# A change to a kernel

A Trainium2 kernel in raw Bass. Each change is traced through the code before it is run; then its result is given, and at the end why.

## The inputs

From the reference program:

~~~python
kernel_name = 'mk_cond_seq_d2_seqx_r2_1e7950'
~~~

The reference program's inputs, by name, type and shape:

~~~text
x: float32 [32, 128, 512]
cond_2048: float32 [32, 1024]
mask_BxS_ff1: float32 [32, 128]
mask_BxSx1_fk1: float32 [32, 128, 1]
L0_cond_norm_w: float32 [512]
L0_cond_norm_b: float32 [512]
L0_cond_q_w: float32 [512, 512]
L0_cond_q_b: float32 [512]
L0_cond_k_w: float32 [512, 512]
L0_cond_k_b: float32 [512]
L0_cond_v_w: float32 [512, 512]
L0_cond_v_b: float32 [512]
L0_cond_emb_w: float32 [1024, 1024]
L0_cond_emb_b: float32 [1024]
L0_cond_sb_norm_w: float32 [512]
L0_cond_sb_norm_b: float32 [512]
L0_cond_out_w: float32 [512, 512]
L0_cond_out_b: float32 [512]
L1_cond_ln_w: float32 [512]
L1_cond_ln_b: float32 [512]
L1_cond_Wq: float32 [512, 512]
L1_cond_bq: float32 [512]
L1_cond_Wk: float32 [512, 512]
L1_cond_bk: float32 [512]
L1_cond_Wv: float32 [512, 512]
L1_cond_bv: float32 [512]
L1_cond_W_emb: float32 [1024, 1024]
L1_cond_b_emb: float32 [1024]
L1_cond_ln2_w: float32 [512]
L1_cond_ln2_b: float32 [512]
L1_cond_W_out: float32 [512, 512]
L1_cond_b_out: float32 [512]
~~~

## The kernel

This version passes the check below. Parts that the changes do not touch are left out, as marked.

~~~python
from contextlib import ExitStack
import concourse.bass as bass
from concourse import mybir
F32 = mybir.dt.float32
F32R = mybir.dt.float32r
ALU = mybir.AluOpType
ACT = mybir.ActivationFunctionType
AX = mybir.AxisListType
P = 128
GROUP = 2
EPS = 1e-5
MASKED = -1000000.0
# ... lines 13 to 31 left out
def build(nc, t, out):
    B, T, D = t["x"].shape
    TE = t["cond_2048"].shape[1]
    C = D // P
    KE = TE // P
    N = GROUP * P
    G = B // GROUP
    assert T == P and B % (2 * GROUP) == 0 and 4 * B == P
    layers = [
        dict(H=16, nw=t["L0_cond_norm_w"], nb=t["L0_cond_norm_b"],
# ... lines 42 to 45 left out
        dict(H=8, nw=t["L1_cond_ln_w"], nb=t["L1_cond_ln_b"],
# ... lines 47 to 51 left out
    H0, H1 = layers[0]["H"], layers[1]["H"]
    DH0, DH1 = D // H0, D // H1
    HC0 = P // DH0
    WQ, WK, WV, WO = range(4)
    mask_bias = [nc.dram_tensor(f"mask_bias{l}", [B, P], F32, kind="Internal").ap() for l in range(2)]
    middle = nc.dram_tensor("between_layers", [B, T, D], F32, kind="Internal").ap()
    with ExitStack() as ctx:
# ... lines 59 to 69 left out
        place = [{j: j for j in range(4)}, {WK: WQ, WV: WK, WQ: WV, WO: WO}]
# ... lines 71 to 111 left out
        raw = [{j: [halves[1 + j][:, i] for i in range(2)] for j in (WQ, WK, WV)},
               {j: [halves[r][:, i] for i in range(2)] for j, r in ((WK, 1), (WV, 2), (WQ, 1), (WO, 3))}]
        raw[0][WO] = [q_t[:, 1, :].rearrange("p (c n) -> p c n", c=C // 2), v_s[:, 1]]
        cond_rows = v_s[0:B, 0].rearrange("p a b -> p (a b)")
        tanh_rows = z_s[0:B].rearrange("p a n -> p (a n)")
        silu_rows = yn[0:B].rearrange("p a n -> p (a n)")
        mask_rows = [z_a[0:B, l * P:(l + 1) * P] for l in range(2)]
        mask_tmp = [z_a[0:B, 2 * P:4 * P], th[0:B, 0:2 * P]]
        emb_rooms = room[:, 1:3, :].rearrange("p r (k n) -> p (r k) n", k=2)
        emb_prob = prob[:].rearrange("p a h n -> p (a h n)").rearrange("p (k n) -> p k n", k=4)
        emb_w = [[emb_prob[:, k] for k in range(4)] + [emb_rooms[:, k] for k in range(4)],
                 [emb_rooms[:, k % 4] for k in range(KE)]]
# ... lines 124 to 136 stand in the diff
        k_tok = [per_seq[:, b, :] for b in range(GROUP)]
        q_feat = [per_seq[:, GROUP + b, :] for b in range(GROUP)]
        kv_blocks = [per_seq[:, 2 * GROUP + b, :] for b in range(GROUP)]
        k_max = sb("k_max", [P, 2, 2 * GROUP])
        k_sum = sb("k_sum", [P, 2, 2, 2 * GROUP])
        k_rec = sb("k_rec", [P, 2, 2, 2 * GROUP])
        q_max = sb("q_max", [P, H1])
        q_sum = sb("q_sum", [P, H1])
        q_rec = sb("q_rec", [P, 2, GROUP, H1])
        rec0 = sb("rec0", [P, 2, H0])
        once = sem("once")
# ... lines 148 to 150 left out
        mask_in, mask_cut, mask_saved, mask_pe, mask_ready = (
# ... lines 152 to 161 left out
        TURN = {(0, WQ): 1, (0, WK): 2, (0, WV): 3, (1, WK): 4, (1, WV): 5, (1, WQ): 6}
# ... lines 163 to 169 left out
        s = stages("stats aggr rstd_a rstd_b neg_mean xn_full xn_turned xt_high xt_low "
                   "ka_pe kb_pe ka_out kb_out v_pe v_add v_mask mask_now qk_pe pv "
                   "y_norm stats2 aggr2 rstd2_a rstd2_b neg_mean2 yn_full h_pe z_a_full z_full tanh_full s_full "
                   "s_high s_low o_pe o_out res_full y_pe")
# ... lines 174 to 213 left out
        def _(sp):
# ... lines 215 to 245 left out
            def load_mask(f, b):
                sp.wait_ge(mask_saved, 16)
                sp.wait_ge(*done(s["masked3"], f + (b - 2)))
                at = f + b
                row = mask_bias[0][at.const:at.const + 1, :] if at.reg is None else mask_bias[0][bass.ds(at.value(), 1), :]
                sp.dma_start(mask_row[:, b, :], row.broadcast_to([P, P])).then_inc(s["mask_row_in"][b].sem, 16)
# ... lines 252 to 258 left out
            def load_back(l, k, b):
                sp.wait_ge(*landed(s["stored"], k + (-GROUP), b))
                sp.dma_start(x_res[:, b, :], sequence(src[l], k + (b - B * l))).then_inc(s["res_in"][b].sem, 16)
            def store(l, at, b, buf=x_out):
                sp.wait_ge(*done(s["o_out"], at))
                sp.dma_start(sequence(dst[l], at + (-B * l)), buf[:, b, :]).then_inc(s["stored"][b].sem, 16)
            def start():
                load_front(0, pair(0))
                load_norm(0)
                load_weight(0, WQ)
                load_weight(0, WK)
                load_wide(0, WV, VALUE_BIAS[0])
                load_col(0, QB, WQ, par_in[0])
# ... lines 272 to 277 left out
                load_wide(0, WO, OUT_BIAS[0])
# ... lines 279 to 281 left out
                load_weight(0, WO)
                load_emb(0, range(4))
                for j in (WQ, WK):
# ... lines 285 to 288 left out
                sp.dma_start(mask_bias[0], mask_tmp[0][:, P:2 * P]).then_inc(mask_saved, 16)
                for b in range(GROUP):
                    load_mask(pair(0), b)
                load_norm(1)
                for i, name in ((W2, "w2"), (B2, "b2"), (KB, WK)):
                    load_col(1, i, name, par_in[1])
                load_wide(1, WQ, QUERY_BIAS)
                load_wide(1, WV, VALUE_BIAS[1])
                load_wide(1, WO, OUT_BIAS[1])
                sp.wait_ge(mask_cut, 4)
                sp.dma_start(mask_bias[1], mask_tmp[1][:, P:2 * P]).then_inc(mask_saved, 16)
                sp.wait_ge(bias_sum_pe, 3)
# ... lines 301 to 322 stand in the diff
                    load_weight(1, WV)
                if i == G - 2:
                    sp.wait_ge(mask_saved, 32)
                    load_mask_pair(n)
                    sp.wait_ge(bias_pe, TURN[1, WK])
                    sp.wait_ge(w_split[1][WK], 1)
# ... lines 329 to 351 stand in the diff
                    store(1, k + (b - GROUP), b)
                    load_back(1, k, b)
                for at, buf in ((k, x_out), (f, x_in)):
                    for b in range(GROUP):
                        store(1, at + b, b, buf)
            start()
            steps(sp, step0, (0,))
            loop(sp, step0, *LOOPS[0])
            steps(sp, step0, (G - 3, G - 2))
            steps(sp, step_mixed, (G - 1,))
            steps(sp, step1, (G, G + 1))
# ... lines 363 to 369 left out
        def _(pool):
# ... lines 371 to 392 left out
            def norm1(n, b):
                pool.wait_ge(*landed(s["x_in_full"], n, b))
                rsqrt_norm(b, 0, "aggr", "rstd_a", "rstd_b", "neg_mean", "xn_full",
                           x_in[:, b, :], xn[:, b, :], n + b, "xn_turned")
# ... lines 397 to 409 left out
            def add_shift(k, b):
                pool.wait_ge(*done(s["z_a_full"], k + b))
                pool.wait_ge(*done(s["s_full"], k + (b - 2)))
                pool.tensor_tensor(chunks(z_s[:, b, :]), chunks(z_a[:]), film_of(0, 1, k + b), ALU.add
                                   ).then_inc(s["z_full"].sem, 1)
            def residual(l, k, b, buf=x_res):
                if buf is x_res:
                    pool.wait_ge(*landed(s["res_in"], k, b))
                else:
                    pool.wait_ge(*done(s["xn_full"], k + b))
                    pool.wait_ge(*done(s["stats"], k + b))
                pool.tensor_tensor(buf[:, b, :], buf[:, b, :], wide[:, OUT_BIAS[l], :], ALU.add
                                   ).then_inc(s["res_full"].sem, 1)
            def start():
                for b in range(GROUP):
                    norm1(pair(0), b)
                for b in range(GROUP):
                    norm1(pair(1), b)
                pool.wait_ge(mask_ready, 1)
# ... lines 429 to 453 stand in the diff
                residual(1, k, 0)
                norm1(n, 1)
                norm2(k, 0)
                v_mask(f, slot, 0)
                norm2(k, 1)
                residual(1, k, 1)
                v_mask(f, slot, 1)
            def drain(k, f):
                residual(1, k, 0)
                norm2(k, 0)
                v_mask(f, 1, 0)
                norm2(k, 1)
                residual(1, k, 1)
                v_mask(f, 1, 1)
                residual(1, f, 0, x_in)
                residual(1, f, 1, x_in)
# ... lines 470 to 480 left out
        def _(act):
            act.wait_ge(consts, 1)
            def high_part(l, j, some=range(C)):
                act.wait_ge(w_in[l][j], 32)
                act.wait_ge(norm_in[l], 16 * 2)
                if l == 1:
                    act.wait_ge(*done(s[{WK: "pb_pe", WV: "kb_pe", WQ: "v_pe", WO: "o_pe"}[j]], LAST0))
                for c in some:
                    a = raw[l][j][c // 2][:, c % 2]
                    if j == WO:
# ... lines 491 to 500 left out
            def xt_high(n, slot, b):
                act.wait_ge(*done(s["xn_turned"], n + b))
                act.activation(xt_hi[:, slot, :, b * P:(b + 1) * P], chunks(bank[FIRST["X"][b]][:]), ACT.Copy
                               ).then_inc(s["xt_high"].sem, 1)
            def q_out(f, slot, pair):
                act.wait_ge(*done(s["pa_pe" if pair == 0 else "pb_pe"], f))
                act.wait_ge(*done(s["qk_pe"], f + (-GROUP - 1)))
                from_bank = bank[FIRST["Q"][pair]][:].rearrange("p (c n) -> p c n", c=2)
# ... lines 509 to 513 left out
            def k_out(f, slot, pair):
                act.wait_ge(*done(s["ka_pe" if pair == 0 else "kb_pe"], f))
                act.wait_ge(*done(s["qk_pe"], f + (-GROUP - 1)))
                from_bank = bank[FIRST["K"][pair]][:].rearrange("p (c n) -> p c n", c=2)
# ... lines 518 to 522 left out
            def exps(k, b, some):
                act.wait_ge(*done(s["rec"], k + (b - 2)))
                for g in some:
                    act.wait_ge(*done(s[f"neg{g}"], k + b))
                    for c in range(C):
                        i, h = C * g + c, HC0 * c + g
                        last = act.activation(prob[:, b, i, :], prob[:, b, i, :], ACT.Exp, bias=neg_max[:, b, i:i + 1],
                                              accum_out=row_sum[:, b, h:h + 1])
                    last.then_inc(s[f"exp{g}"].sem, 1)
            def prob_turned(k, b, some):
                act.wait_ge(*done(s["pv"], k + (b - 1)))
                for g in some:
                    act.wait_ge(*done(s[f"pt_pe{g}"], k + b))
                    act.activation(prob_t[:, g, :], bank[FIRST["PT"][g % 2]][:], ACT.Copy).then_inc(s[f"pt_out{g}"].sem, 1)
            def y_t_out(k, b):
                act.wait_ge(*done(s["pv"], k + b))
                act.wait_ge(*done(s["y_pe"], k + (b - 1)))
                act.activation(y_t[:], bank[FIRST["PV"][b]][:], ACT.Copy).then_inc(s["pv_out"].sem, 1)
            def film1(k, b, bk=SECOND):
# ... lines 542 to 544 left out
                for c in range(C):
                    scale, shift = (film_ab[:, 1, i, c, at.const:at.const + 1] if at.reg is None
                                    else film_ab[:, 1, i, c, bass.ds(at.value(), 1)] for i in range(2))
                    last = act.activation(z_s[:, b, c * P:(c + 1) * P], bank[bk["H"][b]][:, c * P:(c + 1) * P],
                                          ACT.Identity, bias=shift, scale=scale)
                last.then_inc(s["z_full"].sem, 1)
            def tanh(k, b):
                act.wait_ge(*done(s["z_full"], k + b))
                act.wait_ge(*done(s["s_low"], k + (b - 1)))
                act.wait_ge(*done(s["s_high"], k + (b - 1)))
                act.activation(th[:], z_s[:, b, :], ACT.Tanh, scale=0.5).then_inc(s["tanh_full"].sem, 1)
            def s_high(k, b):
                act.wait_ge(*done(s["s_full"], k + b))
                act.wait_ge(*done(s["o_pe"], k + (b - 2)))
                act.activation(s_hi[:, b, :], s_s[:], ACT.Copy).then_inc(s["s_high"].sem, 1)
# ... lines 560 to 579 left out
            def start():
                f = pair(0)
                high_part(0, WQ, (0, 1))
                xt_high(f, 0, 0)
                high_part(0, WQ, (2, 3))
                xt_high(f, 0, 1)
                bias_part_out(0, WQ, 2)
                high_part(0, WK)
                act.wait_ge(bias_dve, 1)
                q_out(f, 0, 0)
                bias_part_out(0, WK, 3)
                high_part(0, WV)
                act.wait_ge(cond_in, 16)
                act.activation(tanh_rows, cond_rows, ACT.Tanh, scale=0.5).then_inc(cond_act, 1)
                q_out(f, 0, 1)
                bias_part_out(0, WV, 2)
                high_part(0, WO)
                act.wait_ge(bias_dve, 2)
                k_out(f, 0, 0)
                k_out(f, 0, 1)
# ... lines 600 to 610 stand in the diff
                q_out(f, slot, 0)
                prob_turned(k, 0, (0,))
# ... lines 613 to 618 stand in the diff
                prob_turned(k, 0, (3,))
                exps(k, 1, (1,))
                if i == G - 3:
                    bias_part_out(1, WK, 6)
                y_t_out(k, 0)
                k_out(f, slot, 0)
                prob_turned(k, 1, (0,))
                exps(k, 1, (2,))
                prob_turned(k, 1, (1,))
                exps(k, 1, (3,))
                k_out(f, slot, 1)
                if i == G - 2:
                    bias_part_out(1, WV, 6)
                    high_part(1, WK, (0, 1))
                prob_turned(k, 1, (2, 3))
# ... lines 634 to 656 stand in the diff
                exps(k, 1, (1,))
                bias_part_out(1, WQ, 1)
                y_t_out(k, 0)
                prob_turned(k, 1, (0,))
                exps(k, 1, (2,))
                prob_turned(k, 1, (1,))
                exps(k, 1, (3,))
# ... lines 664 to 672 stand in the diff
                q_exps(f, slot, 0)
                q_exps(f, slot, 1)
            def step1(i, n, f, k, late, slot):
                kt_out(k, 0)
                if i == G:
                    tanh(late + (-1), 1)
                qt_out(k, 0)
                kt_out(k, 1)
                if i != G:
                    q_exps(k, 1 - slot, 1)
                s_high(late + (-1), 1)
# ... lines 684 to 686 left out
                if i == G:
                    high_part(1, WO)
                    act.wait_ge(film_dve, 6)
                film1(k, 0)
                tanh(k, 0)
                q_exps(f, slot, 0)
                s_high(k, 0)
                film1(k, 1)
                xt_high(n, 1 - slot, 0)
                xt_high(n, 1 - slot, 1)
                tanh(k, 1)
            def drain(k, f):
# ... lines 699 to 702 left out
                s_high(k + (-GROUP), 1)
# ... lines 704 to 708 left out
                tanh(k, 0)
                kt_out(f, 0, DRAIN)
                kt_out(f, 1, DRAIN)
                s_high(k, 0)
                film1(k, 1)
                qt_out(f, 0, DRAIN)
                tanh(k, 1)
                q_exps(f, 1, 1)
                qt_out(f, 1, DRAIN)
                s_high(k, 1)
                for b in range(GROUP):
                    film1(f, b, DRAIN)
                    tanh(f, b)
                    s_high(f, b)
# ... lines 723 to 731 left out
        def _(dve):
# ... lines 733 to 743 left out
            def low_part(l, j, some=range(C)):
                for c in some:
                    dve.wait_ge(w_high[l][j], c + 1)
                    last = dve.scalar_tensor_tensor(out=lo[l][j][:, c], in0=raw[l][j][c // 2][:, c % 2],
                                                    scalar=0.5 if j == WO else col[:, l, NW, c:c + 1],
                                                    in1=hi[l][j][:, c].bitcast(F32), op0=ALU.mult, op1=ALU.subtract)
                if C - 1 in some:
                    last.then_inc(w_split[l][j], 1)
# ... lines 752 to 759 left out
            def embed_sum(l, part, b):
# ... lines 761 to 773 left out
            def film(l, b):
                per_col = lambda i: col[:, l, i, :].rearrange("p (c o) -> p c o", o=1).broadcast_to([P, C, B])
                scale, shift = (bank[b][:, i * C * B:(i + 1) * C * B].rearrange("p (c b) -> p c b", b=B) for i in range(2))
                dve.wait_ge(film_pe, l + 1)
                dve.wait_ge(par_in[l], PARS[l])
                for i, p in enumerate((W2, B2)):
                    dve.scalar_tensor_tensor(out=film_ab[:, l, i], in0=scale, scalar=1.0, in1=per_col(p),
                                             op0=ALU.add, op1=ALU.mult).then_inc(film_dve, 1)
                dve.wait_ge(film_dve, 3 * l + 2)
                dve.tensor_tensor(film_ab[:, l, 1], film_ab[:, l, 1], shift, ALU.add).then_inc(film_dve, 1)
# ... lines 784 to 790 left out
            def stats1(n, b):
                dve.wait_ge(*landed(s["x_in_full"], n, b))
                moments(0, b, x_in[:, b, :], "stats", "aggr", n + b)
            def xt_low(n, slot, b):
                dve.wait_ge(*done(s["xt_high"], n + b))
                hs = xt_hi[:, slot, :, b * P:(b + 1) * P]
                dve.tensor_tensor(xt_lo[:, slot, :, b * P:(b + 1) * P], chunks(bank[FIRST["X"][b]][:]), hs.bitcast(F32),
                                  ALU.subtract).then_inc(s["xt_low"].sem, 1)
            def softmax(k, b, some):
                if 0 in some:
                    dve.wait_ge(*landed(s["mask_row_in"], k, b))
                row = mask_row[:, b, :].rearrange("p (o n) -> p o n", o=1).broadcast_to([P, HC0, P])
                for c in some:
                    heads = slice(HC0 * c, HC0 * (c + 1))
                    dve.wait_ge(*done(s["qk_pe"], k + b))
                    dve.wait_ge(*done(s[f"pt_pe{c}"], k + (b - 2)))
                    dve.tensor_tensor(prob[:, b, heads, :], bank[c][:].rearrange("p (r n) -> p r n", r=HC0), row,
                                      ALU.add).then_inc(s[f"masked{c}"].sem, 1)
                    dve.wait_ge(*done(s[f"masked{c}"], k + b))
                    dve.tensor_reduce(neg_max[:, b, heads], prob[:, b, heads, :], AX.X, ALU.max, negate=True
                                      ).then_inc(s[f"neg{c}"].sem, 1)
# ... lines 812 to 815 left out
            def v_add(l, bk, f, slot, b):
                dve.wait_ge(*done(s["v_pe"], f + b))
                dve.wait_ge(*done(s["pv"], f + (b - 2 * GROUP)))
                dve.tensor_tensor(v_s[:, slot, b, :], bank[bk["V"][b]][:], wide[:, VALUE_BIAS[l], :], ALU.add
                                  ).then_inc(s["v_add"].sem, 1)
            def y_norm(l, k, kslot, b, bk=SECOND):
# ... lines 822 to 824 left out
                if l == 0:
                    dve.wait_ge(*done(s["rec"], k + b))
                    yb, h, rc = bank[FIRST["Y"][b]], H0, rec0[:, b, :]
                else:
                    dve.wait_ge(*done(s["qrec"], k + b))
                    yb, h, rc = bank[bk["Y"][b]], H1, q_rec[:, kslot, b, :]
                hv = lambda ap: ap.rearrange("p (h e) -> p h e", h=h)
                dve.tensor_tensor(hv(y_s[:]), hv(yb[:]),
                                  rc.rearrange("p (h o) -> p h o", o=1).broadcast_to([P, h, D // h]),
                                  ALU.mult).then_inc(s["y_norm"].sem, 1)
                dve.wait_ge(*done(s["y_norm"], k + b))
                moments(1, b, y_s[:], "stats2", "aggr2", k + b)
            def film_scale(k, b):
                dve.wait_ge(*done(s["h_pe"], k + b))
                dve.wait_ge(*done(s["z_full"], k + (b - 1)))
                dve.tensor_tensor(chunks(z_a[:]), chunks(bank[FIRST["H"][b]][:]), film_of(0, 0, k + b),
                                  ALU.mult).then_inc(s["z_a_full"].sem, 1)
            def silu(k, b):
                dve.wait_ge(*done(s["tanh_full"], k + b))
                dve.wait_ge(*done(s["s_high"], k + (b - 1)))
                dve.wait_ge(*done(s["s_low"], k + (b - 1)))
                dve.scalar_tensor_tensor(out=s_s[:], in0=th[:], scalar=1.0, in1=z_s[:, b, :],
                                         op0=ALU.add, op1=ALU.mult).then_inc(s["s_full"].sem, 1)
            def s_low_part(k, b):
                dve.wait_ge(*done(s["s_high"], k + b))
                dve.wait_ge(*done(s["o_pe"], k + (b - 2)))
                dve.tensor_tensor(s_lo[:, b, :], s_s[:], s_hi[:, b, :].bitcast(F32), ALU.subtract
                                  ).then_inc(s["s_low"].sem, 1)
            def output(bk, at, b, buf=x_res):
                dve.wait_ge(*done(s["o_pe"], at + b))
                dve.wait_ge(*done(s["res_full"], at + b))
                dve.tensor_tensor(buf[:, b, :], bank[bk["O"][b]][:], buf[:, b, :], ALU.add
                                  ).then_inc(s["o_out"].sem, 1)
            def k_soft(f, slot, pair):
# ... lines 859 to 863 left out
                from_bank = bank[SECOND["K"][pair]][:].rearrange("p (c n) -> p c n", c=2)
# ... lines 865 to 872 left out
                dve.tensor_reduce(k_max[:, pair, :], k_exp[:, slot, pair * D:(pair + 1) * D].rearrange("p (g n) -> p g n", n=P),
                                  AX.X, ALU.max, negate=True).then_inc(s[f"kmax{pair}"].sem, GROUP)
# ... lines 875 to 880 left out
            def q_add(bk, f, b):
                dve.wait_ge(*done(s["q_pe"], f + b))
                dve.wait_ge(*done(s["qsub"], f + (b - 1)))
                dve.tensor_tensor(q_tmp[:], bank[bk["Q"][b]][:], wide[:, QUERY_BIAS, :], ALU.add).then_inc(s["q_add"].sem, 1)
            def q_soft(f, slot, b):
                dve.wait_ge(*done(s["q_add"], f + b))
                qv = q_tmp[:].rearrange("p (h e) -> p h e", h=H1)
                dve.tensor_reduce(q_max[:], qv, AX.X, ALU.max).then_inc(s["qmax"].sem, 1)
# ... lines 889 to 894 left out
            def q_sums(f, slot, b):
                dve.wait_ge(*done(s["qexp"], f + b))
                dve.wait_ge(*done(s["qrec"], f + (b - 1)))
                dve.tensor_reduce(q_sum[:], q_exp[:, slot, b, :].rearrange("p (h e) -> p h e", h=H1), AX.X, ALU.add
                                  ).then_inc(s["qsum"].sem, 1)
                dve.wait_ge(*done(s["qsum"], f + b))
                dve.wait_ge(*done(s["y_norm"], f + (b - 2 * GROUP)))
# ... lines 902 to 912 left out
            def start():
                f = pair(0)
                for b in range(GROUP):
                    stats1(f, b)
                spread_norm_b(0)
                low_part(0, WQ, (0, 1))
                xt_low(f, 0, 0)
                low_part(0, WQ, (2, 3))
                xt_low(f, 0, 1)
                low_part(0, WK)
                bias_col(0, WQ, QB, 5)
                cut_mask(0)
                low_part(0, WV)
                for b in range(GROUP):
                    stats1(pair(1), b)
# ... lines 928 to 932 left out
                dve.tensor_copy(mask_col[:], bank[4][:, 0:2 * B]).then_inc(mask_ready, 1)
                low_part(0, WO)
                dve.wait_ge(cond_pe, 1)
                dve.tensor_scalar(silu_cond.rearrange("p k b -> p (k b)"), bank[2][:, 0:KE * B], 0.5, None, ALU.mult
                                  ).then_inc(cond_dve, 1)
                bias_wide(0, WV, VALUE_BIAS[0], 5)
                dve.wait_ge(bias_dve, TURN[0, WV])
                v_add(0, FIRST, f, 0, 0)
                cut_mask(1)
                v_add(0, FIRST, f, 0, 1)
                for b in range(GROUP):
# ... lines 944 to 972 stand in the diff
                    embed_sum(1, 1, 6)
# ... lines 974 to 1037 stand in the diff
                else:
                    output(SECOND, late + (-1), 0)
                q_sums(k, 1 - slot, 0)
                q_sums(k, 1 - slot, 1)
                kv_out(k, 1 - slot, 0)
                k_soft(f, slot, 0)
                stats1(n, 0)
                output(LAST_OUT if i == G else SECOND, late + (-1), 1)
                stats1(n, 1)
                k_soft(f, slot, 1)
                y_norm(1, k, 1 - slot, 0)
                kv_out(k, 1 - slot, 1)
                v_add(1, SECOND, f, slot, 0)
                y_norm(1, k, 1 - slot, 1)
                k_inverse(f, slot)
                if i == G:
                    low_part(1, WO)
                q_add(SECOND, f, 0)
                q_soft(f, slot, 0)
                silu(k, 0)
                v_add(1, SECOND, f, slot, 1)
                s_low_part(k, 0)
                q_add(SECOND, f, 1)
                xt_low(n, 1 - slot, 0)
                xt_low(n, 1 - slot, 1)
                q_soft(f, slot, 1)
                silu(k, 1)
                s_low_part(k, 1)
            def drain(k, f):
                output(LATE, k + (-GROUP), 0)
# ... lines 1068 to 1072 left out
                y_norm(1, k, 0, 0)
                kv_out(k, 0, 1)
                v_add(1, DRAIN, f, 1, 0)
                y_norm(1, k, 0, 1)
# ... lines 1077 to 1079 left out
                output(LATE, k + (-GROUP), 1)
                q_sums(f, 1, 0)
                v_add(1, DRAIN, f, 1, 1)
                silu(k, 0)
                s_low_part(k, 0)
# ... lines 1085 to 1088 left out
                y_norm(1, f, 1, 0, DRAIN)
                silu(k, 1)
                s_low_part(k, 1)
                q_sums(f, 1, 1)
                y_norm(1, f, 1, 1, DRAIN)
                output(LATER, k, 0)
                silu(f, 0)
                s_low_part(f, 0)
                output(LATER, k, 1)
                silu(f, 1)
                s_low_part(f, 1)
                output(DRAIN, f, 0, x_in)
                output(DRAIN, f, 1, x_in)
# ... lines 1102 to 1110 left out
        def _(pe):
            pe.wait_ge(consts, 1)
            before = {}
            def claim(b, *those):
                for sm, at in before.get(b, ()):
                    pe.wait_ge(*done(sm, at))
                before[b] = those
            def recount(reg, shift):
                for b, those in before.items():
                    before[b] = tuple((sm, At(reg, at.const + shift)) for sm, at in those)
            def times(signal, n):
                return Stage(signal), At(None, n - 1)
            def need(l, j):
                pe.wait_ge(w_split[l][j], 1)
            def bias_part(l, j, b):
                claim(b, times(bias_act, TURN[l, j]))
                pe.wait_ge(spread, l + 1)
                pe.wait_ge(w_in[l][j], 32)
                for c in range(C):
                    last = pe.matmul(bank[b][32 * c:32 * (c + 1), :], norm_b_32[:, c, :], raw[l][j][c // 2][:, c % 2],
                                     start=True, stop=True, tile_position=(0, 32 * c))
                last.then_inc(bias_pe, 1)
            def bias_sum(l, j, b, as_column):
                n = TURN[l, j]
                claim(b, times(bias_dve, n))
# ... lines 1136 to 1144 left out
            def embed(l, some, b, sums):
                claim(b, times(emb_dve, sums))
# ... lines 1147 to 1155 left out
            def film(l, b):
                claim(b, times(film_dve, 3 * (l + 1)))
                pe.wait_ge(emb_dve, EMB_SUMS[2 * l])
                for k in range(2 * C):
                    last = pe.matmul(bank[b][:, k * B:(k + 1) * B], emb_sum[l][:, (k % C) * P:(k % C + 1) * P],
                                     pick[:, (k // C) * B:(k // C + 1) * B], start=True, stop=True)
                last.then_inc(film_pe, 1)
            def turn(n, b):
                claim(FIRST["X"][b], (s["xt_low"], n + b))
                pe.wait_ge(*done(s["xn_full"], n + b))
                for c in range(C):
                    last = pe.transpose(bank[FIRST["X"][b]][:, c * P:(c + 1) * P], xn[:, b, c * P:(c + 1) * P], ident[:])
# ... lines 1168 to 1172 left out
            def project(l, f, slot, w, pair, to, sm, reader):
                claim(to, (s[reader], f))
                pe.wait_ge(*done(s["xt_low"], f + (GROUP - 1)))
# ... lines 1176 to 1182 left out
            def project_rows(l, f, slot, b, w, to, sm, reader):
                claim(to, (s[reader], f + b))
# ... lines 1185 to 1188 left out
            def queries0(f, slot, pair):
                project(0, f, slot, WQ, pair, FIRST["Q"][pair], ("pa_pe", "pb_pe")[pair], ("pa_out", "pb_out")[pair])
            def keys(l, f, slot, pair):
                project(l, f, slot, WK, pair, (FIRST, SECOND)[l]["K"][pair], ("ka_pe", "kb_pe")[pair],
                        ("ka_out", "kb_out")[pair])
            def values(l, bk, f, slot, b):
                project_rows(l, f, slot, b, WV, bk["V"][b], "v_pe", "v_add")
            def queries1(bk, f, slot, b):
                project_rows(1, f, slot, b, WQ, bk["Q"][b], "q_pe", "q_add")
            def scores(k, kslot, b):
# ... lines 1199 to 1203 left out
                for g in range(HC0):
                    claim(g, (s[f"masked{g}"], k + b))
# ... lines 1206 to 1212 left out
            def turn_probs(k, b, some):
                for g in some:
                    to = FIRST["PT"][g % 2]
                    pe.wait_ge(*done(s[f"exp{g}"], k + b))
                    claim(to, (s[f"pt_out{g}"], k + b))
                    for c in range(C):
                        last = pe.transpose(bank[to][:, c * P:(c + 1) * P], prob[:, b, C * g + c, :], ident[:])
                    last.then_inc(s[f"pt_pe{g}"].sem, 1)
            def weigh(k, kslot, b):
                to = FIRST["PV"][b]
                claim(to, (s["pv_out"], k + b))
                pe.wait_ge(*done(s["v_mask"], k + b))
                for g in range(HC0):
                    pe.wait_ge(*done(s[f"pt_out{g}"], k + b))
                for c in range(C):
                    for g in range(HC0):
                        h = HC0 * c + g
                        last = pe.matmul(bank[to][DH0 * g:DH0 * (g + 1), c * P:(c + 1) * P],
                                         v_s[:, kslot, b, h * DH0:(h + 1) * DH0], prob_t[:, g, c * P:(c + 1) * P],
                                         start=True, stop=True, tile_position=(0, DH0 * g))
                last.then_inc(s["pv"].sem, 1)
            def y_rows(k, b):
                to = FIRST["Y"][b]
                claim(to, (s["y_norm"], k + b))
# ... lines 1237 to 1240 left out
            def turn_yn(l, k, b, bk=SECOND):
                to = (FIRST, bk)[l]["H"][b]
                claim(to, (s["z_full" if l else "z_a_full"], k + b))
                pe.wait_ge(*done(s["yn_full"], k + b))
                for c in range(C):
                    last = pe.transpose(bank[to][:, c * P:(c + 1) * P], yn[:, b, c * P:(c + 1) * P], ident[:])
                last.then_inc(s["h_pe"].sem, 1)
            def output(l, bk, at, b):
                to = bk["O"][b]
                claim(to, (s["o_out"], at + b))
                pe.wait_ge(*done(s["s_low"], at + b))
                for kc in range(C):
                    last = three(bank[to][:], s_hi[:, b, kc * P:(kc + 1) * P], s_lo[:, b, kc * P:(kc + 1) * P],
                                 hi[l][WO][:, kc, :], lo[l][WO][:, kc, :], kc == 0, kc == C - 1)
                last.then_inc(s["o_pe"].sem, 1)
            def turn_k(k, kslot, b, bk=SECOND):
                to = bk["KT"][b]
                claim(to, (s["kt_out"], k + b))
# ... lines 1259 to 1264 left out
            def turn_q(k, kslot, b, bk=SECOND):
                to = bk["QT"][b]
                claim(to, (s["qt_out"], k + b))
# ... lines 1268 to 1271 left out
            def keys_values(k, kslot, b, bk=SECOND):
                to = bk["KV"][b]
                claim(to, (s["att_out"], k + b))
# ... lines 1275 to 1283 left out
            def query(k, b, bk=SECOND):
                to = bk["Y"][b]
                claim(to, (s["y_norm"], k + b))
# ... lines 1287 to 1292 left out
            def start():
# ... lines 1294 to 1296 left out
                bias_part(0, WQ, 2)
                need(0, WQ)
                queries0(f, 0, 0)
                bias_sum(0, WQ, 5, True)
                bias_part(0, WK, 3)
                queries0(f, 0, 1)
                claim(4, times(mask_ready, 1))
# ... lines 1304 to 1307 left out
                bias_part(0, WV, 2)
                need(0, WK)
# ... lines 1310 to 1312 left out
                claim(2, times(cond_dve, 2))
                pe.wait_ge(cond_dve, 1)
                for k in range(KE):
                    last = pe.transpose(bank[2][:, k * B:(k + 1) * B], silu_rows[:, k * P:(k + 1) * P], ident[0:B, 0:B])
                last.then_inc(cond_pe, 1)
                need(0, WV)
                values(0, FIRST, f, 0, 0)
                bias_sum(0, WV, 5, False)
                values(0, FIRST, f, 0, 1)
                for b in range(GROUP):
                    turn(pair(1), b)
                embed(0, range(KE), 5, EMB_SUMS[0])
# ... lines 1325 to 1337 stand in the diff
                keys(0, f, slot, 0)
                if i == G - 3:
                    bias_part(1, WK, 6)
                weigh(k, 1 - slot, 0)
                turn_probs(k, 1, (0, 1))
# ... lines 1343 to 1379 stand in the diff
                bias_part(1, WQ, 1)
# ... lines 1381 to 1406 stand in the diff
                keys_values(k, 1 - slot, 0)
                if i == G:
                    output(0, LAST_OUT, late + (-1), 1)
                else:
                    output(1, SECOND, late + (-1), 1)
                keys(1, f, slot, 1)
                query(k, 0)
                keys_values(k, 1 - slot, 1)
                values(1, SECOND, f, slot, 0)
                query(k, 1)
                queries1(SECOND, f, slot, 0)
                turn_yn(1, k, 0)
                values(1, SECOND, f, slot, 1)
                queries1(SECOND, f, slot, 1)
                turn_yn(1, k, 1)
                turn(n, 0)
                turn(n, 1)
            def drain(k, f):
# ... lines 1425 to 1427 left out
                output(1, LATE, k + (-GROUP), 0)
# ... lines 1429 to 1437 left out
                output(1, LATE, k + (-GROUP), 1)
                values(1, DRAIN, f, 1, 1)
                turn_yn(1, k, 0)
# ... lines 1441 to 1443 left out
                turn_yn(1, k, 1)
# ... lines 1445 to 1450 left out
                output(1, LATER, k, 0)
                turn_yn(1, f, 0, DRAIN)
                output(1, LATER, k, 1)
                turn_yn(1, f, 1, DRAIN)
                output(1, DRAIN, f, 0)
                output(1, DRAIN, f, 1)
# ... lines 1457 to 1480 left out
~~~

## The check

Each version is built for the chip and then run in the instruction-level simulator with its race detector on. The run must end, and the outputs must be finite and agree with the reference within bounds. A version can fail by a data race, a semaphore race, a deadlock, NaN or inf, wrong values, a read of memory that it has not written, or a refusal by the build. The simulator fills memory that was never written with NaN and refuses most reads of bytes that still belong to an earlier tile.

## Change 1, to the kernel above

~~~diff
--- before.py
+++ after.py
@@ -124,13 +124,13 @@
         emb_bias = [y_s, spare]
         emb_sum = [yn[:, 0, :], spare[:]]
         bank = [ctx.enter_context(nc.psum_tensor(f"bank{i}", [P, D], F32)) for i in range(8)]
-        FIRST = dict(X=(0, 1), PT=(4, 5), Q=(6, 7), K=(0, 1), V=(3, 4), PV=(7, 7), Y=(2, 2), H=(6, 7), O=(5, 6))
+        FIRST = dict(X=(0, 1), PT=(4, 5), Q=(6, 7), K=(0, 1), V=(3, 4), PV=(7, 7), Y=(2, 2), H=(6, 5), O=(6, 7))
         SECOND = dict(X=(0, 1), K=(6, 7), V=(0, 6), Q=(2, 4), KT=(2, 4), QT=(3, 3), KV=(4, 4), Y=(5, 1), H=(3, 7), O=(5, 1))
         MIXED = FIRST | dict(K=(6, 7), V=(0, 1), Q=(3, 4))
         LATE = dict(O=(5, 3))
         LATER = dict(O=(6, 3))
         DRAIN = SECOND | dict(V=(0, 6), Q=(2, 2), KT=(4, 5), QT=(1, 0), KV=(4, 5), Y=(2, 1), H=(0, 4), O=(5, 7))
-        LAST_OUT = dict(O=(None, 1))
+        LAST_OUT = dict(O=(7, 1))
         k_exp = q_t
         q_exp = room[:, 0, :].rearrange("p (s b d) -> p s b d", s=2, b=GROUP)
         per_seq = prob[:].rearrange("p a h n -> p (a h n)").rearrange("p (j d) -> p j d", d=D)
@@ -301,22 +301,23 @@
                 load_emb_bias(1, eb1_in)
             def step0(i, n, f, k, late, slot):
                 load_front(1 if i == G - 2 else 0, n)
-                load_back(0, k, 0)
                 if i == 0:
+                    load_back(0, k, 0)
                     load_back(0, k, 1)
                     sp.wait_ge(emb_pe, KE)
                     load_emb(1, range(4))
                 load_mask(f, 0)
                 if late:
+                    store(0, late + (-1), 0)
+                    load_back(0, k, 0)
+                load_mask(f, 1)
+                if late:
                     store(0, late, 1)
-                if i != 0:
                     load_back(0, k, 1)
-                load_mask(f, 1)
                 if i == 0:
                     for j in range(4):
                         sp.wait_ge(emb_pe, KE + j + 1)
                         load_emb(1, (4 + j,))
-                store(0, k, 0)
                 if i == 0:
                     sp.wait_ge(emb_pe, 2 * KE)
                     load_weight(1, WK)
@@ -329,23 +330,18 @@
                     load_weight(1, WQ)
             def step_mixed(i, n, f, k, late, slot):
                 load_front(1, n)
+                store(0, late + (-1), 0)
                 load_back(0, k, 0)
                 store(0, late, 1)
                 load_back(0, k, 1)
                 load_mask_pair(n)
                 sp.wait_ge(*done(s["pv"], LAST0))
                 load_weight(1, WO)
-                store(0, k, 0)
             def step1(i, n, f, k, late, slot):
                 load_front(1, n)
-                if i == G:
-                    load_back(1, k, 0)
-                    store(0, late, 1)
-                else:
-                    store(1, late + (-1), 0)
-                    load_back(1, k, 0)
-                    store(1, late, 1)
-                load_back(1, k, 1)
+                for b in range(GROUP):
+                    store(0 if i == G else 1, late + (b - 1), b)
+                    load_back(1, k, b)
                 load_mask_pair(n)
             def drain(k, f):
                 for b in range(GROUP):
@@ -429,25 +425,28 @@
                 for b in range(GROUP):
                     v_mask(pair(0), 0, b)
             def step0(i, n, f, k, late, slot):
+                if late:
+                    add_shift(late + (-1), 1)
                 norm1(n, 0)
+                norm1(n, 1)
                 if i == 0:
                     pool.wait_ge(par_in[0], PARS[0])
                 residual(0, k, 0)
-                norm1(n, 1)
                 norm2(k, 0)
-                residual(0, k, 1)
                 v_mask(f, slot, 0)
                 if i == 0:
                     pool.wait_ge(film_dve, 3)
                 add_shift(k, 0)
                 norm2(k, 1)
+                residual(0, k, 1)
                 v_mask(f, slot, 1)
                 if i == G - 1:
                     for g in range(2):
                         pool.wait_ge(*done(s[f"pt_pe{g}"], LAST0))
                     pool.memset(per_seq[:, 2 * GROUP:3 * GROUP, :], 0.0).then_inc(zeroed, 1)
-                add_shift(k, 1)
             def step1(i, n, f, k, late, slot):
+                if i == G:
+                    add_shift(late + (-1), 1)
                 norm1(n, 0)
                 if i == G:
                     pool.wait_ge(par_in[1], PARS[1])
@@ -600,11 +599,9 @@
                 for b in range(GROUP):
                     xt_high(pair(1), 1, b)
             def step0(i, n, f, k, late, slot):
+                exps(k, 0, (0,))
                 if late:
                     tanh(late + (-1), 1)
-                exps(k, 0, (0,))
-                if late:
-                    s_high(late + (-1), 1)
                 exps(k, 0, (1,))
                 if i == 0:
                     act.wait_ge(w_split[0][WO], 1)
@@ -613,6 +610,8 @@
                 exps(k, 0, (2,))
                 prob_turned(k, 0, (1,))
                 exps(k, 0, (3,))
+                if late:
+                    s_high(late + (-1), 1)
                 q_out(f, slot, 1)
                 prob_turned(k, 0, (2,))
                 exps(k, 1, (0,))
@@ -634,23 +633,23 @@
                 if i == G - 2:
                     high_part(1, WK, (2, 3))
                 y_t_out(k, 1)
+                xt_high(n, 1 - slot, 0)
+                xt_high(n, 1 - slot, 1)
                 if i == 0:
                     act.wait_ge(mask_saved, 32)
                 tanh(k, 0)
-                xt_high(n, 1 - slot, 0)
-                xt_high(n, 1 - slot, 1)
                 s_high(k, 0)
                 if i == G - 2:
                     high_part(1, WV)
             def step_mixed(i, n, f, k, late, slot):
+                exps(k, 0, (0,))
                 tanh(late + (-1), 1)
-                exps(k, 0, (0,))
-                s_high(late + (-1), 1)
                 exps(k, 0, (1,))
                 prob_turned(k, 0, (0,))
                 exps(k, 0, (2,))
                 prob_turned(k, 0, (1,))
                 exps(k, 0, (3,))
+                s_high(late + (-1), 1)
                 prob_turned(k, 0, (2,))
                 exps(k, 1, (0,))
                 prob_turned(k, 0, (3,))
@@ -664,9 +663,9 @@
                 prob_turned(k, 1, (2, 3))
                 high_part(1, WQ)
                 y_t_out(k, 1)
-                tanh(k, 0)
                 xt_high(n, 1 - slot, 0)
                 xt_high(n, 1 - slot, 1)
+                tanh(k, 0)
                 s_high(k, 0)
                 k_exps(f, slot, 0)
                 k_exps(f, slot, 1)
@@ -944,29 +943,31 @@
                     xt_low(pair(1), 1, b)
                 embed_sum(0, 0, 5)
             def step0(i, n, f, k, late, slot):
+                softmax(k, 0, (0, 1))
                 if late:
                     film_scale(late + (-1), 1)
+                if i == 0:
+                    film(0, 5)
+                softmax(k, 0, (2, 3))
+                if late:
+                    silu(late + (-1), 1)
+                stats1(n, 0)
+                softmax(k, 1, (0,))
+                if late:
+                    s_low_part(late + (-1), 1)
+                softmax(k, 1, (1, 2))
+                if late:
+                    output(FIRST, late + (-1), 0)
+                if i == 0:
+                    embed_sum(1, 0, 6)
                 if i == G - 3:
                     spread_norm_b(1)
-                softmax(k, 0, (0, 1))
-                if i == 0:
-                    film(0, 5)
-                if late:
-                    silu(late + (-1), 1)
-                softmax(k, 0, (2,))
-                if late:
-                    s_low_part(late + (-1), 1)
-                softmax(k, 0, (3,))
-                stats1(n, 0)
-                softmax(k, 1, (0, 1, 2))
-                if late:
-                    output(FIRST, late + (-1), 1)
-                if i == 0:
-                    embed_sum(1, 0, 6)
                 softmax(k, 1, (3,))
                 stats1(n, 1)
                 sums_inverse(k, 0)
                 y_norm(0, k, 1 - slot, 0)
+                if late:
+                    output(FIRST, late + (-1), 1)
                 sums_inverse(k, 1)
                 v_add(0, FIRST, f, slot, 0)
                 if i == 0:
@@ -974,64 +975,64 @@
                 if i == G - 3:
                     bias_col(1, WK, KB, 6)
                 if i == 0:
-                    dve.wait_ge(mask_saved, 16)
+                    film(1, 6)
+                    dve.wait_ge(mask_saved, 32)
                     dve.wait_ge(film_dve, 3)
                 film_scale(k, 0)
                 if i == G - 2:
                     low_part(1, WK, (0, 1))
+                xt_low(n, 1 - slot, 0)
+                xt_low(n, 1 - slot, 1)
+                y_norm(0, k, 1 - slot, 1)
                 silu(k, 0)
                 if i == G - 2:
                     bias_wide(1, WV, VALUE_BIAS[1], 3)
-                y_norm(0, k, 1 - slot, 1)
                 s_low_part(k, 0)
-                xt_low(n, 1 - slot, 0)
-                xt_low(n, 1 - slot, 1)
                 v_add(0, FIRST, f, slot, 1)
                 if i == G - 2:
                     low_part(1, WK, (2, 3))
                     low_part(1, WV)
-                output(FIRST, k, 0)
-                if i == 0:
-                    film(1, 6)
             def step_mixed(i, n, f, k, late, slot):
+                softmax(k, 0, (0, 1))
                 film_scale(late + (-1), 1)
-                softmax(k, 0, (0, 1))
+                softmax(k, 0, (2, 3))
                 silu(late + (-1), 1)
-                softmax(k, 0, (2,))
-                s_low_part(late + (-1), 1)
-                softmax(k, 0, (3,))
                 dve.wait_ge(bias_dve, TURN[1, WK])
                 k_soft(f, slot, 0)
                 stats1(n, 0)
-                softmax(k, 1, (0, 1, 2))
-                output(FIRST, late + (-1), 1)
+                softmax(k, 1, (0,))
+                s_low_part(late + (-1), 1)
+                softmax(k, 1, (1, 2))
+                output(FIRST, late + (-1), 0)
                 softmax(k, 1, (3,))
                 k_soft(f, slot, 1)
                 stats1(n, 1)
                 sums_inverse(k, 0)
                 y_norm(0, k, 1 - slot, 0)
+                output(FIRST, late + (-1), 1)
                 sums_inverse(k, 1)
                 dve.wait_ge(bias_dve, TURN[1, WV])
                 v_add(1, MIXED, f, slot, 0)
                 v_add(1, MIXED, f, slot, 1)
+                low_part(1, WQ, (0, 1))
                 film_scale(k, 0)
-                low_part(1, WQ)
-                silu(k, 0)
-                y_norm(0, k, 1 - slot, 1)
-                s_low_part(k, 0)
+                low_part(1, WQ, (2, 3))
                 xt_low(n, 1 - slot, 0)
                 xt_low(n, 1 - slot, 1)
+                y_norm(0, k, 1 - slot, 1)
                 bias_wide(1, WQ, QUERY_BIAS, 4)
+                silu(k, 0)
+                s_low_part(k, 0)
                 dve.wait_ge(bias_dve, TURN[1, WQ])
                 q_add(MIXED, f, 0)
                 q_soft(f, slot, 0)
-                output(FIRST, k, 0)
                 k_inverse(f, slot)
                 q_add(MIXED, f, 1)
                 q_soft(f, slot, 1)
             def step1(i, n, f, k, late, slot):
                 if i == G:
                     film_scale(late + (-1), 1)
+                    output(LAST_OUT, late + (-1), 0)
                     silu(late + (-1), 1)
                     s_low_part(late + (-1), 1)
                     dve.wait_ge(zeroed, 1)
@@ -1325,13 +1326,17 @@
             def step0(i, n, f, k, late, slot):
                 scores(k, 1 - slot, 0)
                 queries0(f, slot, 0)
+                if late:
+                    turn_yn(0, late + (-1), 1)
                 if i == 0:
                     film(0, 5)
                 queries0(f, slot, 1)
                 turn_probs(k, 0, (0, 1))
                 scores(k, 1 - slot, 1)
+                if i == 1:
+                    need(0, WO)
                 if late:
-                    output(0, FIRST, late + (-1), 1)
+                    output(0, FIRST, late + (-1), 0)
                 if i == 0:
                     embed(1, range(4), 6, EMB_SUMS[1])
                 turn_probs(k, 0, (2, 3))
@@ -1343,37 +1348,34 @@
                 y_rows(k, 0)
                 if i == G - 2:
                     bias_part(1, WV, 6)
+                if late:
+                    output(0, FIRST, late + (-1), 1)
                 keys(0, f, slot, 1)
+                turn_probs(k, 1, (2, 3))
                 values(0, FIRST, f, slot, 0)
                 if i == 0:
                     embed(1, range(4, KE), 6, EMB_SUMS[2])
                 if i == G - 3:
                     bias_sum(1, WK, 6, True)
-                turn_probs(k, 1, (2, 3))
+                weigh(k, 1 - slot, 1)
+                if i == 0:
+                    film(1, 6)
                 turn_yn(0, k, 0)
-                weigh(k, 1 - slot, 1)
                 if i == G - 2:
                     bias_sum(1, WV, 3, False)
                 turn(n, 0)
                 turn(n, 1)
                 y_rows(k, 1)
                 values(0, FIRST, f, slot, 1)
-                if i == 0:
-                    need(0, WO)
-                output(0, FIRST, k, 0)
-                turn_yn(0, k, 1)
-                if i == 0:
-                    kept = before[6]
-                    film(1, 6)
-                    claim(6, *kept)
             def step_mixed(i, n, f, k, late, slot):
                 scores(k, 1 - slot, 0)
                 need(1, WK)
                 keys(1, f, slot, 0)
+                turn_yn(0, late + (-1), 1)
                 keys(1, f, slot, 1)
                 turn_probs(k, 0, (0, 1))
                 scores(k, 1 - slot, 1)
-                output(0, FIRST, late + (-1), 1)
+                output(0, FIRST, late + (-1), 0)
                 turn_probs(k, 0, (2, 3))
                 need(1, WV)
                 values(1, MIXED, f, slot, 0)
@@ -1381,26 +1383,29 @@
                 weigh(k, 1 - slot, 0)
                 turn_probs(k, 1, (0, 1))
                 y_rows(k, 0)
+                output(0, FIRST, late + (-1), 1)
+                turn_probs(k, 1, (2, 3))
                 values(1, MIXED, f, slot, 1)
-                turn_probs(k, 1, (2, 3))
+                weigh(k, 1 - slot, 1)
                 turn_yn(0, k, 0)
-                weigh(k, 1 - slot, 1)
                 bias_sum(1, WQ, 4, False)
                 turn(n, 0)
                 turn(n, 1)
                 y_rows(k, 1)
                 need(1, WQ)
                 queries1(MIXED, f, slot, 0)
-                output(0, FIRST, k, 0)
-                turn_yn(0, k, 1)
                 queries1(MIXED, f, slot, 1)
             def step1(i, n, f, k, late, slot):
+                if i == G:
+                    turn_yn(0, late + (-1), 1)
                 turn_k(k, 1 - slot, 0)
                 turn_q(k, 1 - slot, 0)
                 turn_k(k, 1 - slot, 1)
                 if i == G + 1:
                     need(1, WO)
-                if i != G:
+                if i == G:
+                    output(0, LAST_OUT, late + (-1), 0)
+                else:
                     output(1, SECOND, late + (-1), 0)
                 keys(1, f, slot, 0)
                 turn_q(k, 1 - slot, 1)
~~~

### Trace

1. Hunks in order.
- `FIRST`: H becomes (6,5), O becomes (6,7). `LAST_OUT` gains bank 7.
- SP: store and `load_back` of half 0 move into the next step; `x_res`, `stored`, `res_in`.
- Pool: `add_shift(late-1, 1)` opens the next step; `norm1(n, 1)` is earlier, `residual(0, k, 1)` later.
- ACT: `tanh` and `s_high` of the late half are later; `xt_high` precedes `tanh(k, 0)`.
- DVE: `film_scale`, `silu`, both `output`s, `film(1, 6)`, `spread_norm_b(1)` move; `mask_saved` becomes 32.
- PE: `turn_yn(late-1, 1)` and both outputs move; `need(0, WO)` sits at i == 1; `kept` is gone.

2. Indices. For the step with k, `late` is k-1: `store(0, late, 1)` waits `o_out` at `late`, which `output(.., late+(-1), 1)` signals. So `late+(-1)` is k-2, the previous half 0. Trip i=1: k=2, late=1, outputs 0 then 1. Stage counts must rise in sequence order. `h_pe`, `z_a_full`, `z_full`, `tanh_full`, `s_full`, `s_high`, `s_low` each go late, then k; `o_pe` and `o_out` go late-1, then late. All run 0,1,2,3 without a swap.

3. Bank 5, steady trip. It carries `turn_yn(0, late-1, 1)`, then PT for g=1,3. The first claim waits the previous step's `pt_out3`. `turn_probs(k, 0, (0, 1))` then waits `z_a_full` at late, which DVE raises in `film_scale(late-1, 1)` from `bank[FIRST["H"][b]]`, the same bank 5. At i=0 there is no late half, and `film(0, 5)` is followed by `turn_probs` waiting `film_dve`. No conflict remains on bank 5.

4. Bank 6: `queries0(.., 0)` waits `z_a_full` at k-2; `output(late-1, 0)` waits `pa_out`; `turn_yn(0, k, 0)` waits `o_out`. Bank 7: `queries0(.., 1)` waits `pv_out` at late; `weigh(k, 0)` waits `pb_out`; `output(late-1, 1)` waits `pv_out` at k; `weigh(k, 1)` waits `o_out` at late. Each reader's signal gates the next writer.

5. Does the loop entry survive without `kept`? `recount` turns every entry of `before` into a register count, so a leftover `film_dve` entry would be wrong. At i=0 bank 6 goes Q, embed, embed, `film(1, 6)`, then `turn_yn(0, k, 0)`, whose claim replaces the film entry. Bank 5 ends with `pt_out3`, bank 7 with `pv_out`, as in a steady trip.

6. `if i == 1: need(0, WO)`: could the loop body never have i equal to 1? The loop helper is left out. Even then, PE's `output` waits `s_low` at late-1. That follows ACT's `s_high(k, 0)` of step 0, and ACT waited `w_split[0][WO]` earlier in that step. The split weights are ordered by that chain either way.

7. Cycle between SP, Pool and DVE? `residual(0, k, 0)` waits `res_in` of k, after `store(0, late-1, 0)`, after DVE `output(FIRST, late-1, 0)`. That output needs `res_full` at late-1 from the previous step and PE's output, which needs `s_low` at late-1, also from the previous step, and `pa_out` from ACT. SP before the store needs only `masked3` at k. Pool before the residual needs `stats1(n, 1)`, which DVE issues after that output, with nothing between needing this residual.

8. Half 1: `residual(0, k, 1)` needs the load behind `store(0, late, 1)`, hence DVE `output(late-1, 1)`, placed after `y_norm(0, k, 0)`. PE reaches the matching output after `y_rows(k, 0)`; its claim needs `y_t_out(k, 0)`, which ACT issues before `k_out(f, slot, 1)`. ACT's `k_out(.., 1)` then needs `keys(0, f, slot, 1)`, just after that output. `turn_probs(k, 1, (2, 3))` needs `exps(k, 1, (3,))`, before `k_out(.., 1)` on ACT. No wait points backward. `load_mask(f, 1)` before the store waits `masked3` at k+1, earlier on DVE.

9. Late half through ACT and DVE: Pool's `add_shift(late-1, 1)` waits `film_scale`, which waits only for `turn_yn` after `queries0(.., 0)`. `tanh` follows, ahead of `exps(k, 0, (1,))`; DVE issues `softmax(2, 3)` before `silu`, so `s_high` after `exps(k, 0, (3,))` is fed. `s_low_part` comes after `softmax(k, 1, (0,))`, whose scores need softmax of half 0 and, ahead of them on PE, `turn_probs(k, 0, (0, 1))`. Acyclic.

10. Single buffers. `z_a`: `film_scale(k, 0)` waits `z_full` at k-1, the late half. `th`: `tanh` waits `s_high` and `s_low` at k-1. `s_s`: `silu` waits the same two. `s_hi[:, 0]`: `s_high(k, 0)` waits `o_pe` at k-2, exactly the delayed output. `yn[:, 1]` is now read in the next step; `norm2`'s guard is left out, but y_norm(k, 1) precedes norm2(k, 1), and its input comes through `y_rows(k, 1)`, which PE issues after `turn_yn(late-1, 1)`. The overwrite is ordered even without that guard.

11. `x_res`: `load_back(0, k, b)` waits `landed(s["stored"], k-2, b)`, and the store waits `o_out`. The issuing queue waits on the completion count, which is what the Trainium skill's DMA page asks of a dependent DMA.

12. i=0 on DVE: `film(1, 6)` waits `film_pe` 2. PE issues that film after `weigh(k, 1)`, whose claim on bank 7 is `pv_out` at k, and whose `prob_turned` inputs depend on softmaxes already issued. `embed_sum(1, 1, 6)` precedes it. `mask_saved` 32 is reached by SP's start after `mask_cut` 4, raised by DVE's start; SP's later `bias_sum_pe` wait follows that DMA. The stronger wait closes.

13. `spread_norm_b(1)` at G-3 moves behind `output(late-1, 0)`. PE's `bias_part(1, WK, 6)` waits `spread` at 2; DVE up to there needs PE only through `scores(k, 1)` and the first output, both earlier on PE. The `norm_b_32` storage is left out. On bank 6, `bias_part` claims after `o_out`, and `turn_yn(0, k, 0)` comes after `bias_sum` and waits `bias_dve`. At G-2, `turn_yn` waits `bias_act` for WV; ACT's part-out follows `k_out(.., 1)`, already fed.

14. Mixed step: output half 0 on bank 6 claims `ka_out` from `k_soft(f, slot, 0)`, which DVE issues before that output; half 1 on bank 7 claims `pv_out`. `low_part(1, WQ, (0, 1))` before `film_scale(k, 0)` needs ACT's `high_part(1, WQ)`, which does not depend on `film_scale(k, 0)`. Bank 4 `bias_sum` is read by `bias_wide` before `q_add(.., 1)`.

15. i = G: `turn_yn` bank 5 waits `pt_out3`; `query(k, 0)`, the next user of 5, waits `z_a_full`. `output(0, LAST_OUT, late-1, 0)` on bank 7 waits `pv_out`, and DVE reads `bank[bk["O"][b]]` = 7. `keys(1, f, slot, 1)` on bank 7 then waits `o_out`. DVE's output stands before `q_sums`, where later steps keep theirs, and PE's position matches. SP stores 0 then 1, each before its `load_back(1, ..)`, so `residual(1, k, b)` is fed. `high_part(1, WO)` waits `o_pe` at LAST0, still after half 1.

16. The riskiest new access is the delayed half-1 transpose of `yn` in bank 5, shared with the transposed probabilities; it is closed by `claim(to, (s["z_full" if l else "z_a_full"], k + b))` in `turn_yn` and the claim in `turn_probs`. The renumbered banks, late indices and hand-over steps agree across engines, and no printed line leaves a cycle or an unordered pair. The forecast is a pass, with residual doubt about storage in left-out lines.

Verdict before the run: it passes the check (chance of passing: 83 in 100).

### Result

The version passed the check.

## Why change 1 passed

A near version deadlocked:

~~~text
DeadlockException: Deadlock detected!
simulate(): machine quiescent with 13 timeline(s) still parked — deadlock:
  Core 0: ACT waits for PE, PE waits for ACT.
  The program has branches, so an instruction said to be still to come may never run.
  Core 0: ACT is stuck at I-2195 (EventSemaphore, just before kernel.py:499): bias_pe (Sem133) is 5 and must be >= 6. PE I-6708 (Matmult, kernel.py:1131) would add 1, but comes 21 instructions after I-6684, where PE is stuck.
[cut]
~~~

From that version to this one:

~~~diff
--- before.py
+++ after.py
@@ -1380,9 +1380,9 @@
                 need(1, WV)
                 values(1, MIXED, f, slot, 0)
+                bias_part(1, WQ, 1)
                 weigh(k, 1 - slot, 0)
                 turn_probs(k, 1, (0, 1))
                 y_rows(k, 0)
                 output(0, FIRST, late + (-1), 1)
-                bias_part(1, WQ, 1)
                 turn_probs(k, 1, (2, 3))
                 values(1, MIXED, f, slot, 1)
~~~

The easiest break was in `step_mixed`, where `output(0, FIRST, late + (-1), 1)` is now the next user of bank 7 after `weigh(k, 1 - slot, 0)`. Its claim waits `pv_out` of k half 0, which ACT raises in `y_t_out(k, 0)`. ACT issues that only after `bias_part_out(1, WQ, 1)`, which needs PE's `bias_part(1, WQ, 1)`. PE issues `bias_part` before `weigh`, so the chain runs forward. Its own bank 1 claim waits `masked1` of k+1, from `softmax(k, 1, (1, 2))`, which needs only PE work already issued.

The near version put `bias_part` after that output. PE then needed `pv_out` from ACT, and ACT needed `bias_pe`. The message says so: ACT's `bias_pe` "is 5 and must be >= 6", and `TURN[1, WQ]` is 6; the missing add, I-6708, comes 21 instructions after I-6684, where PE is stuck. The printed message does not name PE's semaphore; it is likely `pv_out`, in the output's claim or in `y_rows`, part of whose body is left out. The rule comes from the code and message: on in-order queues, an instruction that another engine needs must not stand behind a wait on that engine's later work.

The trace in hindsight. The forecast was right, but the main risk went untested. Step 14 gives "half 1 on bank 7 claims `pv_out`" without following `bias_part(1, WQ, 1)`, which ACT needs before `y_t_out(k, 0)`. Step 8 traced the matching claim only for `step0`.

Step 13 is false in "needs PE only through `scores(k, 1)` and the first output": DVE also needs `scores(k, 0)` and `h_pe` from `turn_yn(0, late + (-1), 1)`, both earlier on PE, so its conclusion stands. Step 7 is false in "needs only `masked3` at k": `load_mask` also waits `mask_saved` at 16. Step 9 is false in "waits only for `turn_yn`": `film_scale` also waits `z_full` at late-1, which the previous step's `add_shift(k, 0)` raises, so its conclusion stands. Step 1 is false in saying that `load_back` of half 0 moves into the next step: only the store does, and `load_back(0, k, 0)` moves later within its own step.

Steps 10, 12 and 13 lean on left-out lines (`norm2`, `cut_mask`, `norm_b_32`). The pass settles those doubts in the simulator only; a chip was not run.

To carry over. When an output is moved onto a bank freed by another engine's copy, list what that engine issues before the copy, and check that this engine feeds each of those items ahead of the new claim.
